# A change to a kernel

A Trainium2 kernel in raw Bass. Each change is traced through the code before it is run; then its result is given, and at the end why.

## The inputs

From the reference program:

~~~python
kernel_name = 'mk_flamingo_gated_d2_seqx_r4_80ee1b'
~~~

The reference program's inputs, by name, type and shape:

~~~text
x: float32 [64, 128, 256]
ctx_1024: float32 [64, 128, 256]
g_xattn: float32 [2]
g_ffn: float32 [2]
L0_xattn_wq1: float32 [16, 16, 16]
L0_xattn_wk1: float32 [16, 16, 16]
L0_xattn_wq2: float32 [16, 16, 16]
L0_xattn_wk2: float32 [16, 16, 16]
L0_xattn_wv: float32 [16, 16, 16]
L0_xattn_wo: float32 [256, 256]
L0_xattn_gain: float32 []
L0_ffn_w_gate: float32 [1024, 256]
L0_ffn_w_up: float32 [1024, 256]
L0_ffn_w_down: float32 [256, 1024]
L1_xattn_igate_kernel: float32 [768, 4]
L1_xattn_igate_bias: float32 [4]
L1_xattn_fgate_kernel: float32 [768, 4]
L1_xattn_fgate_bias: float32 [4]
L1_xattn_outnorm_scale: float32 [256]
L1_ffn_w1: float32 [1024, 256]
L1_ffn_b1: float32 [1024]
L1_ffn_w2: float32 [256, 1024]
L1_ffn_b2: float32 [256]
~~~

## The kernel

This version passes the check below. Parts that the changes do not touch are left out, as marked.

~~~python
from contextlib import ExitStack
import numpy as np
import concourse.bass as bass
from concourse import mybir
F32 = mybir.dt.float32
F32R = mybir.dt.float32r
BF16 = mybir.dt.bfloat16
ALU = mybir.AluOpType
ACT = mybir.ActivationFunctionType
AX = mybir.AxisListType
RMAX = bass.bass_isa.ReduceOp.max
P = 128
NSEQ = 64
D = 256
BANK = 512
ROUND = 1.5 * 2.0 ** 23
NH0 = 16
HD0 = D // NH0
NPAIR = NH0 // 2
SLOT = 64
KEY_SLOTS = 3
MROW = 3 * HD0
VPAD = 32
class Engine:
    def __init__(self, e):
        self.e, self.reached = e, {}
    def wait_ge(self, sem, value):
        if value > self.reached.get(sem.name, 0):
            self.e.wait_ge(sem, value)
            self.reached[sem.name] = value
class Shared:
    def __init__(self, nc, ctx, t):
        self.nc, self.ctx, self.t = nc, ctx, t
        self.psum = ctx.enter_context(nc.psum_tensor("psum", [P, 8, BANK], F32))
        self.x = self.sb("x_state", [P, NSEQ, D])
        self.ident = self.sb("ident", [P, P])
        self.ones = self.sb("ones", [P, P])
        self.amax = self.sb("amax", [P, NSEQ])
        self.gates = self.sb("gates", [P, 4])
        self.tanh_g = self.sb("tanh_g", [P, 4])
        self.stats = self.sb("norm_stats", [P, 2, 16, 6])
        self.work = self.sb("norm_work", [P, 3, 8])
        self.neg_mean = self.sb("norm_minus_mean", [P, NSEQ])
        self.rstd = self.sb("norm_rstd", [P, NSEQ])
        self.expo = self.sb("norm_minus_half", [P, 8])
        self.s = self.sems("", ("const_loaded", "gates_loaded", "gates_ready", "made", "out_written"))
        self.n = [self.sems(f"norm{k}_", ("moments", "steps", "rstd")) for k in range(4)]
        self.finished = None
        self.s_x = [self.sem(f"x_in{i}") for i in range(4)]
    def sb(self, name, shape, dt=F32):
        return self.ctx.enter_context(self.nc.sbuf_tensor(name, shape, dt))
    def sem(self, name):
        return self.ctx.enter_context(self.nc.semaphore(name))
    def sems(self, prefix, names):
        return {n: self.sem(prefix + n) for n in names}
# ... lines 56 to 60 left out
    def finish(self, w, k, g):
        e, n, size = w.e, self.n[k], self.GROUP[k]
        rows, i = slice(size * g, size * g + size), size * g % 16
        two = lambda c: (self.stats[:, k % 2, i:i + size, c], self.stats[:, k % 2, i:i + size, c + 3])
        var, total, apart = (self.work[:, j, 0:size] for j in range(3))
        w.wait_ge(self.s["made"], 2)
        w.wait_ge(n["moments"], size * g + size)
        if self.finished is not None:
            w.wait_ge(*self.finished)
        self.finished = (n["rstd"], g + 1)
        e.tensor_tensor(apart, *two(1), ALU.subtract).then_inc(n["steps"], 1)
        e.tensor_tensor(total, *two(1), ALU.add).then_inc(n["steps"], 1)
        e.tensor_tensor(var, *two(2), ALU.add).then_inc(n["steps"], 1)
        w.wait_ge(n["steps"], 8 * g + 1)
        e.tensor_tensor(apart, apart, apart, ALU.mult).then_inc(n["steps"], 1)
        w.wait_ge(n["steps"], 8 * g + 3)
        e.tensor_scalar(self.neg_mean[:, rows], total, -0.5, 1.0, ALU.mult, ALU.mult).then_inc(n["steps"], 1)
        e.tensor_scalar(var, var, 1.0 / D, 1e-5, ALU.mult, ALU.add).then_inc(n["steps"], 1)
        w.wait_ge(n["steps"], 8 * g + 4)
        e.tensor_scalar(apart, apart, 0.5, 0.5, ALU.mult, ALU.mult).then_inc(n["steps"], 1)
        w.wait_ge(n["steps"], 8 * g + 7)
        e.tensor_tensor(var, var, apart, ALU.add).then_inc(n["steps"], 1)
        w.wait_ge(n["steps"], 8 * g + 8)
        e.tensor_tensor(self.rstd[:, rows], var, self.expo[:, 0:size], ALU.pow).then_inc(n["rstd"], 1)
# ... lines 85 to 88 left out
    def normed(self, e, out, b):
        return e.tensor_scalar(out, self.x[:, b, :], self.neg_mean[:, b:b + 1], self.rstd[:, b:b + 1], ALU.add, ALU.mult)
def build(nc, t):
    with ExitStack() as ctx:
        sh = Shared(nc, ctx, t)
        with ExitStack() as ctx01:
            with nc.sbuf_tensor("k_stack", [P, KEY_SLOTS, 2, 2, 2, 2, 2, P], F32R) as keys:
# ... lines 96 to 102 stand in the diff
        with ExitStack() as own:
            a1 = Attention1(sh, own, f0, fw)
        with ExitStack() as own:
            f1 = Ffn1(sh, own, a1, fw)
        block = ctx.enter_context(nc.Block())
# ... lines 108 to 115 stand in the diff
        def _(e):
            w, s = Engine(e), sh.s
            e.dma_start(sh.gates[:, 0:2], t["g_xattn"][:].partition_broadcast(P)).then_inc(s["gates_loaded"], 16)
# ... lines 119 to 133 stand in the diff
        def _(e):
# ... lines 135 to 224 stand in the diff
        self.sq = sb("sq", [P, 2, D])
# ... lines 226 to 231 stand in the diff
            "st_pe", "exp", "o_pe", "o_sb", "b_pe", "div", "diff", "pool", "var", "n_t", "n_sb", "wo_pe", "x_new"))
        self.s_ctx = [sh.sem(f"a0_ctx{i}") for i in range(self.NC)]
        self.s_kdma = [sh.sem(f"a0_kdma{i}") for i in range(self.NK)]
# ... lines 235 to 241 stand in the diff
            e.dma_start(sh.x[:, rows, :], t["x"][rows].rearrange("b p d -> p b d")).then_inc(sh.s_x[g % 4], 16)
        def load_context(p):
            c = p % self.NC
            w.wait_ge(s["v_pe"], p - self.NC + 1)
            for h in range(2):
                e.dma_start(self.ctx_t[:, c, h, :, :],
                            t["ctx_t"][2 * p:2 * p + 2, P * h:P * h + P, :].rearrange("b d k -> d b k")).then_inc(self.s_ctx[c], 16)
        def stack_keys(p, r):
            k = p % self.NK
            w.wait_ge(s["k_lo"], 2 * p + r + 1)
            w.wait_ge(s["k_hi"], 2 * p + r + 1)
            w.wait_ge(s["one_rows"], 112)
            w.wait_ge(s["st_pe"], 8 * (p - self.NK + 1) - 1 + r)
            for j in range(2):
                for part, src in ((0, self.k_hi), (1, self.k_lo), (2, self.k_hi)):
                    row = SLOT * j + HD0 * part
                    e.dma_start(self.k_st[row:row + HD0, k, r].rearrange("e t w h s k -> e (t w) (h s k)").bitcast(F32),
                                src[SLOT * j:SLOT * j + SLOT, p % 2, r].rearrange("p h s k -> p (h s k)").bitcast(F32)
                                ).then_inc(self.s_kdma[k], 16)
        def max_rows(b):
            w.wait_ge(s["m_sb"], b + 1)
# ... lines 263 to 278 left out
        for tick in range(self.START, self.END):
            b, u = divmod(tick, 8)
            o, v = divmod(tick - 4, 8)
            if u == 0 and b % 8 == 0 and 0 <= b // 8 < 6:
                load_x(b // 8 + 2)
            if (tick + 26) % 16 == 0 and 2 <= (tick + 26) // 16 < NSEQ // 2:
                load_context((tick + 26) // 16)
            if (tick + 18) % 16 == 0 and 0 <= (tick + 18) // 16 < NSEQ // 2:
                stack_keys((tick + 18) // 16, 0)
            if (tick + 12) % 16 == 0 and 0 <= (tick + 12) // 16 < NSEQ // 2:
# ... lines 289 to 298 stand in the diff
            for h in range(2):
                r = e.matmul(psum[:, 5 + i, h * P:(h + 1) * P], self.wk[:, i, h, :], self.wq[:, i, h, :], start=True, stop=True)
            r.then_inc(s["fold_pe"], 1)
        w.wait_ge(s["prep"], self.FOLDED)
        def max_rows(b):
# ... lines 304 to 306 left out
            elif b + 3 < NSEQ:
                w.wait_ge(s["k_lo"], b + 5)
            else:
                w.wait_ge(s["m_sb"], b)
            e.transpose(psum[0:32, 6, 0:P], self.negm[:, b % 2].rearrange("p j w n -> p (j w n)"), ident[:, :]).then_inc(s["m_t"], 1)
        def keys(p):
            c = p % self.NC
            w.wait_ge(self.s_ctx[c], 32 * (p // self.NC + 1))
            if p == 1:
                w.wait_ge(s["k_lo"], 2)
            else:
                w.wait_ge(s["m_sb"], 2 * p - 3)
            w.wait_ge(s["q_st"], 4 * p - 2)
# ... lines 320 to 324 left out
        def values(p):
            c = p % self.NC
            w.wait_ge(s["prep"], self.FOLDED + 3)
            if p:
                w.wait_ge(s["m_sb"], 2 * p)
            else:
                w.wait_ge(s["k_lo"], 4)
            for i in range(2):
                for h in range(2):
                    o = i * D + h * P
                    r = e.matmul(psum[:, 6, o:o + P], self.ctx_t[:, c, h, i, :], self.wv[:, h, :], start=True, stop=True)
            r.then_inc(s["v_pe"], 1)
# ... lines 337 to 409 left out
        for tick in range(self.START, self.END):
            b, u = divmod(tick, 8)
            o, v = divmod(tick - 4, 8)
            if u % 2 == 0:
                if 0 <= b < NSEQ:
                    maxima(b, u // 2)
                if 0 <= tick - self.LAG - 4 < 8 * NSEQ:
                    weighted(*divmod((tick - self.LAG - 4) // 2, 4))
# ... lines 418 to 421 left out
            else:
                if 0 <= tick - self.LAG < 8 * NSEQ:
                    scores_t(*divmod((tick - self.LAG) // 2, 4))
# ... lines 425 to 430 left out
                if v == 7 and 0 <= o - 3 < NSEQ:
                    project(o - 3)
                if u == 5 and b % 2 and 0 <= b + 3 < NSEQ:
# ... lines 434 to 442 stand in the diff
        for i in range(self.NK):
            for j in range(2):
                r = SLOT * j + MROW
                e.dma_start(self.k_st[r:r + 2, i].rearrange("p r t w h s k -> p (r t w h s k)").bitcast(F32), self.ones_zeros).then_inc(s["one_rows"], 16)
        def k_high(p, r):
            w.wait_ge(s["k_pe"], p + 1)
            if p >= 2:
                self.k_landed(w, p - 2)
            e.activation(self.k_hi[:, p % 2, r].rearrange("p h s k -> p (h s k)"), psum[:, 6 + r, :], ACT.Copy).then_inc(s["k_hi"], 1)
        def values(p):
            w.wait_ge(s["v_pe"], p + 1)
            w.wait_ge(s["zeroed"], 2)
            w.wait_ge(s["o_pe"], 8 * (p - 1))
            e.activation(self.v_pad[:, p % 2].rearrange("p s h c -> p (s h) c")[:, :, 0:HD0],
                         psum[:, 6, :].rearrange("p (n e) -> p n e", e=HD0), ACT.Copy).then_inc(s["v_sb"], 1)
        def q_high(b):
            w.wait_ge(s["q_norm"], b + 1)
            w.wait_ge(s["prep"], 1)
            w.wait_ge(s["q_t"], 2 * b)
            e.activation(self.q_nat[:, :, 0:2 * HD0].rearrange("p h (r e) -> p h r e", r=2).bitcast(F32R),
                         self.xn[:, b % 2].rearrange("p (h e) -> p h e", e=HD0).unsqueeze(2).to_broadcast([P, NH0, 2, HD0]),
                         ACT.Copy).then_inc(s["q_hi"], 1)
        def q_stack(b, half):
            w.wait_ge(s["q_t"], 2 * b + half + 1)
            w.wait_ge(s["st_pe"], 4 * (b - self.NQ + 1))
            e.activation(self.q_st[:, b % self.NQ, 4 * half:4 * half + 4, :], psum[:, 7, :].rearrange("p (n t) -> p n t", n=4),
                         ACT.Copy).then_inc(s["q_st"], 1)
        def max_rows(b):
            w.wait_ge(s["m_t"], b + 1)
            w.wait_ge(self.s_mdma[b % 2], 32 * (b // 2))
            e.activation(self.m_row[:, b % 2, :], psum[0:32, 6, 0:P], ACT.Copy).then_inc(s["m_sb"], 1)
        def exponential(n, j):
            w.wait_ge(s["st_pe"], n + 1)
            w.wait_ge(s["o_pe"], n - 2)
            e.activation(self.prob[:, n % 3, j].rearrange("p n w t -> p (n w t)"), psum[:, 2 + j, :], ACT.Exp).then_inc(s["exp"], 1)
        def out_t(b, hf):
            w.wait_ge(s["o_pe"], 4 * b + 2 * hf + 2)
            w.wait_ge(s["b_pe"], 2 * b + hf - 1)
            e.activation(self.o_t[:, hf].rearrange("p u w t -> p (u w t)"), psum[:, 5, :], ACT.Copy).then_inc(s["o_sb"], 1)
        def normed_t(b):
            w.wait_ge(s["n_t"], b + 1)
            w.wait_ge(s["wo_pe"], b - 1)
            e.activation(self.o_nt[:, b % 2].rearrange("p h t -> p (h t)"), psum[:, 4, 0:D], ACT.Copy).then_inc(s["n_sb"], 1)
        for tick in range(self.START, self.END):
# ... lines 487 to 497 left out
            if u == 2:
                if 0 <= b - 1 < NSEQ:
                    max_rows(b - 1)
                if 0 <= b + 1 < NSEQ:
                    q_stack(b + 1, 0)
            if v == 0 and 0 <= o - 4 < NSEQ:
                normed_t(o - 4)
            if u == 4:
                if 0 <= b + 1 < NSEQ:
# ... lines 507 to 517 stand in the diff
            w.wait_ge(s["fold_pe"], i + 1)
            for h in range(2):
                for r in range(2):
                    rows, o = slice(SLOT * r, SLOT * r + SLOT), h * P + SLOT * r
                    e.tensor_scalar(self.fold[rows, h].rearrange("p (j e t w) -> p w j e t", j=2, t=2, w=2)[:, i],
                                    psum[rows, 5 + i, o:o + SLOT].rearrange("p (t j e) -> p j e t", t=2, j=2), 0.25, None, ALU.mult).then_inc(s["prep"], 1)
# ... lines 524 to 528 left out
        e.tensor_reduce(self.wv_mean[:, :, :], wvb, AX.X, ALU.add).then_inc(s["prep"], 1)
# ... lines 530 to 532 left out
        e.tensor_tensor(wvb, wvb, self.wv_mean[:, :, :].unsqueeze(3).to_broadcast([P, 2, 8, HD0]), ALU.subtract).then_inc(s["prep"], 1)
# ... lines 534 to 536 left out
        def rest_queries(b):
            w.wait_ge(s["q_hi"], b + 1)
            e.tensor_tensor(self.q_nat[:, :, 2 * HD0:3 * HD0].bitcast(F32R), self.xn[:, b % 2].rearrange("p (h e) -> p h e", e=HD0),
                            self.q_nat[:, :, 0:HD0], ALU.subtract).then_inc(s["q_lo"], 1)
        def rest_keys(p, r):
            flat = lambda z: z[:, p % 2, r].rearrange("p h s k -> p (h s k)")
            w.wait_ge(s["k_hi"], 2 * p + r + 1)
            e.tensor_tensor(flat(self.k_lo), psum[:, 6 + r, :], flat(self.k_hi).bitcast(F32),
                            ALU.subtract).then_inc(s["k_lo"], 1)
# ... lines 546 to 566 left out
        def variance(b):
            w.wait_ge(s["pool"], 4 * b + 1)
            e.tensor_reduce(self.var[:, b % 2], self.sq[:, b % 2].rearrange("p (h e) -> p h e", e=HD0), AX.X, ALU.add).then_inc(s["var"], 1)
        def add(b):
            w.wait_ge(s["wo_pe"], b + 1)
            w.wait_ge(s["prep"], self.FOLDED + 5)
            e.scalar_tensor_tensor(out=sh.x[:, b, :], in0=psum[:, 4, 0:D], scalar=self.gate4[:, 0:1], in1=sh.x[:, b, :],
                                   op0=ALU.mult, op1=ALU.add).then_inc(s["x_new"], 1)
        for tick in range(self.START, self.END):
# ... lines 576 to 584 left out
            if v == 4 and 0 <= o - 4 < NSEQ:
                add(o - 4)
# ... lines 587 to 594 left out
            if v == 7 and 0 <= o - 4 < NSEQ:
                w.wait_ge(s["x_new"], o - 3)
                sh.moments(w, 1, o - 4)
# ... lines 598 to 604 stand in the diff
        e.memset(self.v_pad[:, :, :, :, HD0:HD0 + 1], 1.0).then_inc(s["zeroed"], 1)
        e.memset(self.expo[:, :], -0.5).then_inc(s["zeroed"], 1)
        e.memset(self.eps16[:, :], HD0 * 1e-5).then_inc(s["zeroed"], 1)
        w.wait_ge(s["zeroed"], 4)
        sh.finish(w, 0, 0)
        def normed_queries(b):
            sh.wait_rstd(w, 0, b)
            w.wait_ge(s["q_lo"], b - 1)
            w.wait_ge(s["q_hi"], b - 1)
            sh.normed(e, self.xn[:, b % 2], b).then_inc(s["q_norm"], 1)
# ... lines 615 to 618 left out
        def normalise(b):
# ... lines 620 to 622 left out
            e.tensor_tensor(self.rs[:, i], self.var[:, i], self.eps16[:, :], ALU.add).then_inc(s["pool"], 1)
            w.wait_ge(s["pool"], 4 * b + 2)
            e.tensor_tensor(self.rs[:, i], self.rs[:, i], self.expo[:, :], ALU.pow).then_inc(s["pool"], 1)
            w.wait_ge(s["pool"], 4 * b + 3)
            e.tensor_tensor(uh, uh, self.rs[:, i].unsqueeze(2).to_broadcast([P, NH0, HD0]), ALU.mult).then_inc(s["pool"], 1)
# ... lines 628 to 634 stand in the diff
            if 0 <= b + 2 < NSEQ:
# ... lines 636 to 641 stand in the diff
    START, END = -16, NSEQ + 9
    def __init__(self, sh, ctx, a0, tw):
        self.sh, self.a0, self.tw = sh, a0, tw
        sb = lambda name, shape, dt=F32: ctx.enter_context(sh.nc.sbuf_tensor(name, shape, dt))
        self.xn = sb("f0_xn", [P, 16, D])
        self.amax = sb("f0_amax", [P, NSEQ])
        self.qscale = sb("f0_qscale", [P, NSEQ])
        self.s_gate = sb("f0_sgate", [P, NSEQ])
        self.s_up = sb("f0_sup", [P, NSEQ])
# ... lines 651 to 674 stand in the diff
                r = e.transpose(psum[:, 6, h * P:(h + 1) * P], self.xr[:, b % self.XR, h * P:(h + 1) * P], sh.ident[:, :])
            r.then_inc(s["xt_pe"], 1)
        def project(b, bank, weights):
            for h in range(2):
                for c in range(2):
                    r = e.matmul(psum[:, bank + h, :], self.xqt[:, b % 2, c, :], weights[:, c, h * BANK:(h + 1) * BANK], start=c == 0, stop=c == 1)
# ... lines 681 to 692 stand in the diff
                r = e.transpose(psum[:, 4 + i // 4, i % 4 * P:(i % 4 + 1) * P], self.hr[:, b % 2, i * P:(i + 1) * P], sh.ident[:, :])
            r.then_inc(s["ht_pe"], 1)
        def down(b):
            w.wait_ge(s["ht_sb"], b + 1)
            tw.wait_ready(w, 2)
            w.wait_ge(s["x_new"], b)
# ... lines 699 to 716 stand in the diff
            e.activation(self.xqt[:, b % 2].rearrange("p h t -> p (h t)"), psum[:, 6, 0:D], ACT.Copy, bias=-ROUND).then_inc(s["xt_sb"], 1)
        def silu(b):
            w.wait_ge(s["gate_pe"], b + 1)
            w.wait_ge(s["scaled"], 3 * (b // 8) + 3)
            w.wait_ge(s["hid"], b - 1)
            e.activation(self.gact[:, b % 2], psum[:, 0:2, :].rearrange("p j c -> p (j c)"), ACT.Silu,
                         scale=self.s_gate[:, b:b + 1]).then_inc(s["silu"], 1)
# ... lines 724 to 729 stand in the diff
            w.wait_ge(s["ht_pe"], b + 1)
# ... lines 731 to 737 stand in the diff
                silu(b)
            if 0 <= b - 5 < NSEQ:
# ... lines 740 to 748 stand in the diff
        def token_scale(g):
            rows, n = slice(8 * g, 8 * g + 8), self.SCALE * g
            w.wait_ge(s["scale"], n + 2)
            e.tensor_scalar(self.amax[:, rows], self.amax[:, rows], 1e-5, None, ALU.max).then_inc(s["scale"], 1)
            w.wait_ge(s["scale"], n + 3)
            e.reciprocal(self.qscale[:, rows], self.amax[:, rows]).then_inc(s["scale"], 1)
        def hidden(b):
# ... lines 756 to 761 stand in the diff
            w.wait_ge(s["hid"], b + 1)
            e.tensor_reduce(self.hmax[:, b:b + 1], self.hid[:, b % self.HS], AX.X, ALU.max, apply_absolute_value=True).then_inc(s["h_scale"], 1)
        def hidden_scale(q):
            c, n = slice(4 * q, 4 * q + 4), self.HSCALE * q
            w.wait_ge(s["h_scale"], n + 4)
            e.tensor_scalar(self.hmax[:, c], self.hmax[:, c], 1e-5, 1.0 / 127, ALU.max, ALU.mult).then_inc(s["h_scale"], 1)
            w.wait_ge(s["h_scale"], n + 5)
            e.reciprocal(self.hscale[:, c], self.hmax[:, c]).then_inc(s["h_scale"], 1)
        def add(b):
            w.wait_ge(s["down_pe"], b + 1)
# ... lines 772 to 782 stand in the diff
                if b % 4 == 3:
                    hidden_scale(b // 4)
            if 0 <= b - 7 < NSEQ:
                add(b - 7)
            if b % 4 == 0 and 0 <= b + 12 < NSEQ:
                token_max(b + 12)
                if b % 8 == 0:
                    token_scale((b + 12) // 8)
# ... lines 791 to 807 stand in the diff
        def quantise(b):
            w.wait_ge(s["scaled"], 3 * (b // 8) + 1)
            w.wait_ge(s["xt_pe"], b - self.XR + 1)
            e.tensor_scalar(self.xr[:, b % self.XR], self.xn[:, b % 16], self.qscale[:, b:b + 1], ROUND, ALU.mult, ALU.add).then_inc(s["xr"], 1)
# ... lines 812 to 819 stand in the diff
                token_scale((b + 7) // 8)
            if 0 <= b + 4 < NSEQ:
# ... lines 822 to 830 stand in the diff
    WIDE, INIT = 96, 8
    def __init__(self, sh, ctx, f0, fw):
        self.sh, self.f0, self.fw = sh, f0, fw
        NH, HD, GRP = self.NH, self.HD, self.GRP
        sb = lambda name, shape, dt=F32: ctx.enter_context(sh.nc.sbuf_tensor(name, shape, dt))
# ... lines 836 to 848 left out
        self.xn = sb("a1_xn", [P, 4, D])
# ... lines 850 to 872 left out
    def begin(self, w):
        w.wait_ge(self.f0.s["x_new"], NSEQ)
# ... lines 875 to 881 left out
    def sp(self, w):
        self.begin(w)
        sh, s, e, t, NH, GRP = self.sh, self.s, w.e, self.sh.t, self.NH, self.GRP
# ... lines 885 to 945 left out
    def pe(self, w):
        self.begin(w)
        sh, s, e, psum, NH, HD, GRP = self.sh, self.s, w.e, self.sh.psum, self.NH, self.HD, self.GRP
        def turn(g, i):
            j = 2 * g + i
            w.wait_ge(s["xn"], 2 * j + 2)
            if g < self.EARLY:
                bank = 2 * (g % 2) + i
                w.wait_ge(s["qt_sb"], j - 3)
            else:
                bank = 7
# ... lines 957 to 1001 left out
        def values(p):
            self.kt_landed(w, p)
            w.wait_ge(s["load"], 144)
            w.wait_ge(s["v_sb"], p)
            for b in range(2):
                for h in range(2):
                    o = (2 * b + h) * P
                    r = e.matmul(psum[:, 6, o:o + P], self.kt[:, p % 3, h, b, :], self.center[:, :], start=True, stop=True)
            r.then_inc(s["v_pe"], 1)
# ... lines 1011 to 1048 left out
    def act(self, w):
        self.begin(w)
        sh, s, e, psum, NH, HD, GRP = self.sh, self.s, w.e, self.sh.psum, self.NH, self.HD, self.GRP
        def turned(g, i):
            b, bank = GRP * g + 2 * i, 2 * (g % 2) + i if g < self.EARLY else 7
# ... lines 1054 to 1076 left out
        def values(p):
            w.wait_ge(s["v_pe"], p + 1)
            w.wait_ge(s["init"], self.INIT)
            w.wait_ge(s["n_pe"], p - 1)
            e.activation(self.v_aug[:, p % 2, :, 0:NH * (HD + 1)].rearrange("p b (n e) -> p b n e", n=NH)[:, :, :, 0:HD],
                         psum[:, 6, :].rearrange("p (b n e) -> p b n e", b=2, n=NH), ACT.Copy).then_inc(s["v_sb"], 1)
# ... lines 1083 to 1127 left out
    def dve(self, w):
        self.begin(w)
        sh, s, e, psum, NH, HD = self.sh, self.s, w.e, self.sh.psum, self.NH, self.HD
# ... lines 1131 to 1197 left out
        def scale(p):
# ... lines 1199 to 1206 left out
        def add(p):
            w.wait_ge(s["scaled"], p + 1)
            e.tensor_tensor(sh.x[:, 2 * p:2 * p + 2, :], sh.x[:, 2 * p:2 * p + 2, :], self.hn[:, p % 2], ALU.add).then_inc(s["x_new"], 1)
# ... lines 1210 to 1257 left out
        sh, s, e, NH = self.sh, self.s, w.e, self.NH
# ... lines 1259 to 1290 left out
class Ffn1Weights:
    MAX, ROW, SCALE, INV, ROUND = 2, 3, 4, 5, 7
    def __init__(self, sh):
        self.sh = sh
        self.wmax = sh.sb("f1_wmax", [P, 2])
        self.row = sh.sb("f1_wrow", [1, 2])
        self.sw, self.swi = sh.sb("f1_sw", [P, 2]), sh.sb("f1_swi", [P, 2])
        self.w32 = None
        self.s = sh.sems("f1_w_", ("load", "dve", "pe"))
    def load(self, w):
        t = self.sh.t
        w.e.dma_start(self.w32[0][:, :].rearrange("p (c n) -> p c n", c=2), t["w1_t"].rearrange("(c p) n -> p c n", p=P)).then_inc(self.s["load"], 16)
        w.e.dma_start(self.w32[1][:, :].rearrange("p (c n) -> p c n", c=8), t["w2_t"].rearrange("(c p) n -> p c n", p=P)).then_inc(self.s["load"], 16)
# ... lines 1304 to 1322 left out
    def dve_round(self, w, i):
        w.wait_ge(self.s["dve"], self.INV)
        w.e.tensor_scalar(self.w32[i][:, :], self.w32[i][:, :], self.swi[:, i:i + 1], ROUND, ALU.mult, ALU.add).then_inc(self.s["dve"], 1)
class Ffn1:
    H, NHT, CH, RING = 1024, 8, 512, 16
    NC = NSEQ * P // 512
# ... lines 1329 to 1332 left out
    def __init__(self, sh, ctx, a1, fw):
        self.sh, self.a1, self.fw = sh, a1, fw
        sb = lambda name, shape, dt=F32: ctx.enter_context(sh.nc.sbuf_tensor(name, shape, dt))
        CH, NHT = self.CH, self.NHT
        self.w16 = [sb("f1_w16_" + n, [P, 2048], BF16) for n in ("up", "down")]
# ... lines 1338 to 1351 left out
        with ExitStack() as first:
            self.xn = first.enter_context(sh.nc.sbuf_tensor("f1_xn", [P, 8, D], F32))
# ... lines 1354 to 1359 left out
    def begin(self, w):
        w.wait_ge(self.a1.s["x_new"], NSEQ // 2)
        w.wait_ge(self.a1.s["next_max"], NSEQ // 2)
        w.wait_ge(self.sh.n[3]["rstd"], NSEQ // 4)
# ... lines 1364 to 1373 left out
    def sp(self, w):
        self.begin(w)
        sh, s, e, t = self.sh, self.s, w.e, self.sh.t
        e.dma_start(self.b1[:, :], t["b1"][:, :]).then_inc(s["load"], 16)
        e.dma_start(self.b2[:, :], t["b2"][:].partition_broadcast(P)).then_inc(s["load"], 16)
        two = lambda v: self.gel[:, 2 * (v % half):2 * (v % half) + 2].rearrange("p u j t -> p (u j t)")
        half = self.RING // 2
        for v in range(self.OUT // 2):
            w.wait_ge(s["gelu"], 2 * v + 2)
            e.dma_start(t["g_scratch"][v], two(v)).then_inc(self.s_slot[v % half], 16)
        for p in range(self.NC):
            if p >= 2:
                rows = slice(4 * self.chunk(p - 2), 4 * self.chunk(p - 2) + 4)
                w.wait_ge(s["x_new"], 4 * p - 4)
                e.dma_start(t["out"][rows].rearrange("b p d -> p b d"), sh.x[:, rows, :]).then_inc(sh.s["out_written"], 16)
            for v in range(2 * p, min(2 * p + 2, self.OUT // 2)):
                w.wait_ge(s["hr"], 2 * v + 2)
                w.wait_ge(self.s_slot[v % half], 16 * (self.OUT // self.RING + v // half))
                e.dma_start(two(v), t["g_scratch"][v]).then_inc(self.s_slot[v % half], 16)
        for q in range(4 * self.NC - 8, 4 * self.NC, 2):
            rows = slice(4 * self.chunk(q // 4) + q % 4, 4 * self.chunk(q // 4) + q % 4 + 2)
            w.wait_ge(s["x_new"], q + 2)
            e.dma_start(t["out"][rows].rearrange("b p d -> p b d"), sh.x[:, rows, :]).then_inc(sh.s["out_written"], 16)
    def pe(self, w):
        self.begin(w)
        sh, s, e, psum, m1 = self.sh, self.s, w.e, self.sh.psum, self.m1
# ... lines 1400 to 1443 left out
    def act(self, w):
        self.begin(w)
        sh, s, e, psum = self.sh, self.s, w.e, self.sh.psum
# ... lines 1447 to 1449 left out
        def turned(j):
            w.wait_ge(s["xt_pe"], j + 1)
            e.activation(self.xqt[:, :, 2 * j:2 * j + 2, :], psum[:, 6 + j % 2, :].rearrange("p (h i t) -> p h i t", h=2, i=2), ACT.Copy,
                         bias=-ROUND).then_inc(s["xt_sb"], 1)
        def gelu(u):
# ... lines 1455 to 1459 left out
            for j in range(2):
                ht = 2 * (u % 4) + j
                r = e.activation(self.gel[:, u % self.RING, j], psum[:, 2 * (u % 3) + j, :], ACT.Gelu, scale=self.m1[:, 3:4],
                                 bias=self.b1[:, ht:ht + 1])
# ... lines 1464 to 1487 left out
    def dve(self, w):
        self.begin(w)
        sh, s, e, psum, m1 = self.sh, self.s, w.e, self.sh.psum, self.m1
# ... lines 1491 to 1499 left out
        def find_max(u):
            w.wait_ge(s["gelu"], u + 1)
            e.tensor_reduce(self.gmax[:, u:u + 1], self.gel[:, u % self.RING].rearrange("p j t -> p (j t)"), AX.X, ALU.max,
                            apply_absolute_value=True).then_inc(s["gmax"], 1)
# ... lines 1504 to 1509 left out
        def add(q):
# ... lines 1511 to 1551 left out
        sh, s, e = self.sh, self.s, w.e
# ... lines 1553 to 1618 left out
~~~

## The check

Each version is built for the chip and then run in the instruction-level simulator with its race detector on. The run must end, and the outputs must be finite and agree with the reference within bounds. A version can fail by a data race, a semaphore race, a deadlock, NaN or inf, wrong values, a read of memory that it has not written, or a refusal by the build. The simulator fills memory that was never written with NaN and refuses most reads of bytes that still belong to an earlier tile.

## Change 1, to the kernel above

~~~diff
--- before.py
+++ after.py
@@ -96,7 +96,7 @@
                 k_stack = keys
             tw = TernaryWeights(sh, ctx01)
             with ExitStack() as own:
-                a0 = Attention0(sh, own, k_stack, tw)
+                a0 = tw.a0 = Attention0(sh, own, k_stack)
             with ExitStack() as own:
                 f0 = Ffn0(sh, own, a0, tw)
         fw = Ffn1Weights(sh)
@@ -108,8 +108,9 @@
         @block.tensor
         def _(e):
             w = Engine(e)
-            a0.pe(w)
-            f0.pe(w)
+            ahead, rest = f0.pe(w)
+            a0.pe(w, ahead)
+            rest()
             a1.pe(w)
             f1.pe(w)
         @block.scalar
@@ -119,15 +120,17 @@
             e.dma_start(sh.gates[:, 2:4], t["g_ffn"][:].partition_broadcast(P)).then_inc(s["gates_loaded"], 16)
             w.wait_ge(s["gates_loaded"], 32)
             e.activation(sh.tanh_g[:, :], sh.gates[:, :], ACT.Tanh).then_inc(s["gates_ready"], 1)
-            a0.act(w)
-            f0.act(w)
+            ahead, rest = f0.act(w)
+            a0.act(w, ahead)
+            rest()
             a1.act(w)
             f1.act(w)
         @block.vector
         def _(e):
             w = Engine(e)
-            a0.dve(w)
-            f0.dve(w)
+            ahead, rest = f0.dve(w)
+            a0.dve(w, ahead)
+            rest()
             a1.dve(w)
             f1.dve(w)
         @block.gpsimd
@@ -135,90 +138,126 @@
             w, s = Engine(e), sh.s
             e.memset(sh.ones[:, :], 1.0).then_inc(s["made"], 1)
             e.memset(sh.expo[:, :], -0.5).then_inc(s["made"], 1)
-            a0.pool(w)
-            f0.pool(w)
+            ahead, rest = f0.pool(w)
+            a0.pool(w, ahead)
+            rest()
             a1.pool(w)
             f1.pool(w)
         @block.sync
         def _(e):
             w, s = Engine(e), sh.s
-            a0.sp(w)
+            a0.sp(w, f0.sp(w))
             a1.sp(w)
             f1.sp(w)
             w.wait_ge(s["out_written"], 16 * 18)
 class TernaryWeights:
-    W = 2048
-    MEAN, SCALE = 1, 2
-    BANK = 0
+    W, H = 2048, 1024
+    SLOT = 2 * 2 * 2 * 2 * 2 * P
+    MEANS, READY, DOWN_MEAN, DOWN_CLAMPED = 2, (8, 14), 16, 18
     def __init__(self, sh, ctx):
-        self.sh = sh
+        self.sh, self.a0 = sh, None
         sb = lambda name, shape, dt=F32: ctx.enter_context(sh.nc.sbuf_tensor(name, shape, dt))
-        w32 = sb("f0_w32", [P, 3, self.W])
-        self.magnitude = sb("f0_magnitude", [P, self.W])[:, :]
-        w16 = sb("f0_w16", [P, 3, self.W], BF16)
-        sb("keys_rest", [P, KEY_SLOTS * 32 * P - 5 * self.W - self.W // 2])
-        self.w32, self.w16 = [w32[:, i] for i in range(3)], [w16[:, i] for i in range(3)]
-        self.sum, self.mean, self.scale = sb("f0_wsum", [P, 3]), sb("f0_wmean", [P, 3]), sb("f0_wscale", [P, 3])
+        w32_down = sb("f0_w32_down", [P, self.W])
+        w16 = sb("f0_w16", [P, 2, self.W], BF16)
+        w16_down = sb("f0_w16_down", [P, self.W], BF16)
+        self.hqt = sb("f0_hqt", [P, 2, 8, P], BF16)
+        self.hmax, self.hscale, self.s_down = (sb("f0_" + n, [P, NSEQ]) for n in ("hmax", "hscale", "sdown"))
+        sb("f0_slot1_rest", [P, self.SLOT - self.W // 2 - 1024 - 3 * NSEQ])
+        w32 = sb("f0_w32", [P, 2, self.W])
+        self.w32 = [w32[:, 0], w32[:, 1], w32_down[:, :]]
+        self.w16 = [w16[:, 0], w16[:, 1], w16_down[:, :]]
+        self.sum, self.mean, self.scale = sb("f0_wsum", [P, 2, 3]), sb("f0_wmean", [P, 3]), sb("f0_wscale", [P, 3])
         self.s_load = [sh.sem("f0_load_" + n) for n in ("gate", "up", "down")]
-        self.s = sh.sems("f0_w_", ("sum", "pe", "dve", "round"))
+        self.s = sh.sems("f0_w_", ("sum", "pe", "dve", "act"))
+    def half(self, weights, i, h):
+        return weights[i][:, h * self.H:(h + 1) * self.H]
     def load(self, w, i):
         name, tiles = (("w_gate_t", 2), ("w_up_t", 2), ("w_down_t", 8))[i]
+        w.wait_ge(self.a0.s["st_pe"], 8 * (NSEQ // 2 - (2 if i < 2 else 1)))
         w.e.dma_start(self.w32[i].rearrange("p (c n) -> p c n", c=tiles),
                       self.sh.t[name].rearrange("(c p) n -> p c n", p=P)).then_inc(self.s_load[i], 16)
-    def act_sum(self, w, i):
+    def dve_sum(self, w, i, h):
         w.wait_ge(self.s_load[i], 16)
-        w.wait_ge(self.s["sum"], i)
-        w.e.activation(self.magnitude, self.w32[i], ACT.Abs, accum_out=self.sum[:, i:i + 1]).then_inc(self.s["sum"], 1)
-    def pe_means(self, w, bank):
-        w.wait_ge(self.s["sum"], 3)
+        w.e.tensor_reduce(self.sum[:, h, i:i + 1], self.half(self.w32, i, h), AX.X, ALU.add, apply_absolute_value=True).then_inc(self.s["sum"], 1)
+    def act_sum_down(self, w, h):
+        w.wait_ge(self.s_load[2], 16)
+        w.wait_ge(self.a0.s["st_pe"], 4 * NSEQ)
+        w.e.activation(self.half(self.w16, 2, h), self.half(self.w32, 2, h), ACT.Abs, accum_out=self.sum[:, h, 2:3]).then_inc(self.s["act"], 1)
+    def pe_means(self, w, down, bank):
+        c = slice(2, 3) if down else slice(0, 2)
+        if down:
+            w.wait_ge(self.s["act"], 2)
+        else:
+            w.wait_ge(self.s["sum"], 4)
+            w.wait_ge(self.a0.s["max"], 4 * NSEQ)
         w.wait_ge(self.sh.s["made"], 1)
-        w.e.matmul(self.sh.psum[:, bank, 0:3], self.sh.ones[:, :], self.sum[:, :], start=True, stop=True).then_inc(self.s["pe"], 1)
-    def dve_means(self, w, bank):
-        w.wait_ge(self.s["pe"], 1)
-        w.e.tensor_scalar(self.mean[:, :], self.sh.psum[:, bank, 0:3], 1.0 / (256 * 1024), 1e-5, ALU.mult,
-                          ALU.max).then_inc(self.s["dve"], 1)
-        w.wait_ge(self.s["dve"], self.MEAN)
-        w.e.reciprocal(self.scale[:, :], self.mean[:, :]).then_inc(self.s["dve"], 1)
-    def act_round(self, w, i):
-        w.wait_ge(self.s["dve"], self.SCALE)
-        w.e.activation(self.w32[i], self.w32[i], ACT.Copy, scale=self.scale[:, i:i + 1], bias=ROUND).then_inc(self.s["round"], 1)
-    def dve_ternary(self, w, i):
-        w.wait_ge(self.s["round"], i + 1)
-        w.e.tensor_scalar(self.w32[i], self.w32[i], ROUND - 1, ROUND + 1, ALU.max, ALU.min).then_inc(self.s["dve"], 1)
-        w.wait_ge(self.s["dve"], self.SCALE + 2 * i + 1)
-        w.e.tensor_scalar(self.w16[i], self.w32[i], ROUND, None, ALU.subtract).then_inc(self.s["dve"], 1)
+        for h in range(2):
+            r = w.e.matmul(self.sh.psum[:, bank, c], self.sh.ones[:, :], self.sum[:, h, c], start=h == 0, stop=h == 1)
+        r.then_inc(self.s["pe"], 1)
+    def dve_means(self, w, down, bank):
+        c = slice(2, 3) if down else slice(0, 2)
+        n = self.READY[1] if down else 0
+        w.wait_ge(self.s["pe"], 1 + down)
+        w.e.tensor_scalar(self.mean[:, c], self.sh.psum[:, bank, c], 1.0 / (256 * 1024), 1e-5, ALU.mult, ALU.max).then_inc(self.s["dve"], 1)
+        w.wait_ge(self.s["dve"], n + 1)
+        w.e.reciprocal(self.scale[:, c], self.mean[:, c]).then_inc(self.s["dve"], 1)
+    def dve_round(self, w, i, h):
+        w.wait_ge(self.s["dve"], self.MEANS)
+        z = self.half(self.w32, i, h)
+        w.e.tensor_scalar(z, z, self.scale[:, i:i + 1], ROUND, ALU.mult, ALU.add).then_inc(self.s["dve"], 1)
+    def dve_clamp(self, w, i, h):
+        w.wait_ge(self.s["dve"], self.MEANS + 6 * i + h + 1)
+        z = self.half(self.w32, i, h)
+        w.e.tensor_scalar(z, z, ROUND - 1, ROUND + 1, ALU.max, ALU.min).then_inc(self.s["dve"], 1)
+    def dve_ternary(self, w, i, h):
+        w.wait_ge(self.s["dve"], self.MEANS + 6 * i + h + 3)
+        w.wait_ge(self.a0.s["st_pe"], 8 * (NSEQ // 2 - 1))
+        w.e.tensor_scalar(self.half(self.w16, i, h), self.half(self.w32, i, h), ROUND, None, ALU.subtract).then_inc(self.s["dve"], 1)
+    def act_round_down(self, w, h):
+        w.wait_ge(self.s["dve"], self.DOWN_MEAN)
+        z = self.half(self.w32, 2, h)
+        w.e.activation(z, z, ACT.Copy, scale=self.scale[:, 2:3], bias=ROUND).then_inc(self.s["act"], 1)
+    def dve_clamp_down(self, w, h):
+        w.wait_ge(self.s["act"], 2 + h + 1)
+        z = self.half(self.w32, 2, h)
+        w.e.tensor_scalar(z, z, ROUND - 1, ROUND + 1, ALU.max, ALU.min).then_inc(self.s["dve"], 1)
+    def act_ternary_down(self, w, h):
+        w.wait_ge(self.s["dve"], self.DOWN_MEAN + h + 1)
+        w.e.activation(self.half(self.w16, 2, h), self.half(self.w32, 2, h), ACT.Copy, bias=-ROUND).then_inc(self.s["act"], 1)
     def wait_ready(self, w, i):
-        w.wait_ge(self.s["dve"], self.SCALE + 2 * i + 2)
+        if i < 2:
+            w.wait_ge(self.s["dve"], self.READY[i])
+        else:
+            w.wait_ge(self.s["act"], 6)
 class Attention0:
     NQ, NK, NC = 4, KEY_SLOTS, 2
     FOLDED = 1 + 8
     START, END = -24, 8 * NSEQ + 52
     LAG = 16
-    def __init__(self, sh, ctx, k_stack, tw):
-        self.sh, self.tw, self.k_st = sh, tw, k_stack
+    def __init__(self, sh, ctx, k_stack):
+        self.sh, self.k_st = sh, k_stack
         sb = lambda name, shape, dt=F32: ctx.enter_context(sh.nc.sbuf_tensor(name, shape, dt))
         self.wq = sb("wq_bd", [P, 2, 2, P])
         self.wk = sb("wk_bd", [P, 2, 2, P])
         self.fold = sb("fold", [P, 2, P])
         self.wv = sb("wv_bd", [P, 2, P])
         self.wv_mean = sb("wv_mean", [P, 2, 8])
+        self.ctx_t = sb("ctx_t", [P, self.NC, 2, 2, P])
+        self.k_hi = sb("k_hi", [P, 2, 2, 2, 2, P], F32R)
+        self.k_lo = sb("k_lo", [P, 2, 2, 2, 2, P], F32R)
+        self.q_nat = sb("q_nat", [P, NH0, SLOT])
+        self.xn = sb("xn", [P, 2, D])
+        self.q_st = sb("q_stack", [P, self.NQ, NPAIR, P], F32R)
+        self.v_pad = sb("v_pad", [P, 2, 2, NH0, VPAD])
+        self.prob = sb("exp_t", [P, 3, 2, 2, 2, P])
+        self.o_t = sb("o_t", [P, 2, 2, 2, P])
         self.wo = sb("wo", [P, 2, D])
         self.gain = sb("gain", [P, 1])
         self.gate4 = sb("gate4", [P, 1])
         self.expo = sb("minus_half", [P, NH0])
         self.eps16 = sb("eps16", [P, NH0])
-        self.ctx_t = sb("ctx_t", [P, self.NC, 2, 2, P])
-        self.k_hi = sb("k_hi", [P, 2, 2, 2, 2, P], F32R)
-        self.k_lo = sb("k_lo", [P, 2, 2, 2, 2, P], F32R)
-        self.q_st = sb("q_stack", [P, self.NQ, NPAIR, P], F32R)
-        self.q_nat = sb("q_nat", [P, NH0, SLOT])
-        self.xn = sb("xn", [P, 2, D])
-        self.v_pad = sb("v_pad", [P, 2, 2, NH0, VPAD])
         self.negm = sb("neg_max", [P, 2, 2, 2, NPAIR])
         self.m_row = sb("max_rows", [32, 2, P])
-        self.prob = sb("exp_t", [P, 3, 2, 2, 2, P])
-        self.ones_zeros = sh.x[0:2, 48:64, :].rearrange("p b d -> p (b d)")
-        self.o_t = sb("o_t", [P, 2, 2, 2, P])
         self.z_inv = sb("z_inv", [P, 2, 2, NH0])
         self.u12 = sb("u12", [P, 2, 4, 2, 4 * HD0])
         self.u = sb("u", [P, 2, D])
@@ -226,6 +265,7 @@
         self.var = sb("var", [P, 2, NH0])
         self.rs = sb("rs", [P, 2, NH0])
         self.o_nt = sb("o_nt", [P, 2, 2, P])
+        self.ones_zeros = sh.x[0:2, 48:64, :].rearrange("p b d -> p (b d)")
         self.s = sh.sems("a0_", (
             "wqk", "w_loaded", "zeroed", "prep", "one_rows", "fold_pe", "q_norm", "q_hi", "q_lo",
             "q_t", "q_st", "k_pe", "k_hi", "k_lo", "v_pe", "v_sb", "s_pe", "max", "m_t", "m_sb",
@@ -235,7 +275,18 @@
         self.s_mdma = [sh.sem(f"a0_mdma{i}") for i in range(2)]
     def k_landed(self, w, p):
         w.wait_ge(self.s_kdma[p % self.NK], 192 * (p // self.NK + 1))
-    def sp(self, w):
+    def early_free(self, w):
+        s = self.s
+        w.wait_ge(s["q_t"], 2 * NSEQ)
+        w.wait_ge(s["q_lo"], NSEQ)
+        w.wait_ge(s["v_pe"], NSEQ // 2)
+        for p in range(NSEQ // 2 - self.NK, NSEQ // 2):
+            self.k_landed(w, p)
+    def late_free(self, w):
+        w.wait_ge(self.s["st_pe"], 4 * NSEQ)
+        w.wait_ge(self.s["o_pe"], 4 * NSEQ)
+        w.wait_ge(self.s["b_pe"], 2 * NSEQ)
+    def sp(self, w, ahead):
         sh, s, e, t = self.sh, self.s, w.e, self.sh.t
         def load_x(g):
             rows = slice(8 * g, 8 * g + 8)
@@ -289,10 +340,8 @@
                 stack_keys((tick + 12) // 16, 1)
             if u == 3 and 1 <= b <= NSEQ:
                 max_rows(b - 1)
-        w.wait_ge(s["st_pe"], 4 * NSEQ)
-        for i in range(3):
-            self.tw.load(w, i)
-    def pe(self, w):
+            ahead(tick)
+    def pe(self, w, ahead):
         sh, s, e, psum, ident = self.sh, self.s, w.e, self.sh.psum, self.sh.ident
         w.wait_ge(s["wqk"], 64)
         for i in range(2):
@@ -434,9 +483,8 @@
                     keys((b + 3) // 2)
                 if u == 5 and b % 2 == 0 and 0 <= b < NSEQ:
                     values(b // 2)
-        w.wait_ge(s["exp"], 8 * NSEQ)
-        self.tw.pe_means(w, self.tw.BANK)
-    def act(self, w):
+            ahead(tick)
+    def act(self, w, ahead):
         sh, s, e, psum = self.sh, self.s, w.e, self.sh.psum
         e.dma_start(self.ones_zeros, sh.t["one_rows"][:, :]).then_inc(s["one_rows"], 16)
         w.wait_ge(s["one_rows"], 16)
@@ -507,11 +555,8 @@
                     q_stack(b + 1, 1)
             if u == 6 and b % 2 == 0 and 0 <= b < NSEQ:
                 values(b // 2)
-        for i in range(3):
-            self.tw.act_sum(w, i)
-        for i in range(3):
-            self.tw.act_round(w, i)
-    def dve(self, w):
+            ahead(tick)
+    def dve(self, w, ahead):
         sh, s, e, psum = self.sh, self.s, w.e, self.sh.psum
         e.memset(self.q_nat[:, :, :], 0.0).then_inc(s["prep"], 1)
         for i in range(2):
@@ -598,7 +643,8 @@
             if u == 5 and 8 <= b + 10 < NSEQ:
                 sh.wait_x(w, (b + 10) // 8)
                 sh.moments(w, 0, b + 10)
-    def pool(self, w):
+            ahead(tick)
+    def pool(self, w, ahead):
         sh, s, e = self.sh, self.s, w.e
         e.memset(self.v_pad[:, :, :, :, :], 0.0).then_inc(s["zeroed"], 1)
         w.wait_ge(s["zeroed"], 1)
@@ -628,7 +674,7 @@
         for b in range(-3, NSEQ + 5):
             if 8 <= b + 9 < NSEQ and (b + 10) % 8 == 0:
                 sh.finish(w, 0, (b + 9) // 8)
-            if 0 <= b - 5 < NSEQ and (b - 4) % 8 == 0:
+            if 0 <= b - 5 < NSEQ - 8 and (b - 4) % 8 == 0:
                 sh.finish(w, 1, (b - 5) // 8)
             if 0 <= b - 3 < NSEQ:
                 square(b - 3)
@@ -636,6 +682,7 @@
                 normed_queries(b + 2)
             if 0 <= b - 3 < NSEQ:
                 normalise(b - 3)
+            ahead(b)
 class Ffn0:
     H, NHT, HS = 1024, 8, 8
     XR = 4
@@ -651,24 +698,26 @@
         self.xr = sb("f0_xr", [P, self.XR, D])
         self.xqt = sb("f0_xqt", [P, 2, 2, P], BF16)
         self.gact = sb("f0_act", [P, 2, self.H])
+        sb("f0_rest", [P, 528])
         self.hid = sb("f0_hid", [P, self.HS, self.H])
-        self.hmax = sb("f0_hmax", [P, NSEQ])
-        self.hscale = sb("f0_hscale", [P, NSEQ])
-        self.s_down = sb("f0_sdown", [P, NSEQ])
         self.hr = sb("f0_hr", [P, 2, self.H])
-        self.hqt = sb("f0_hqt", [P, 2, self.NHT, P], BF16)
+        self.hmax, self.hscale, self.s_down, self.hqt = tw.hmax, tw.hscale, tw.s_down, tw.hqt
         self.s = sh.sems("f0_", ("xn", "scale", "scaled", "xr", "xt_pe", "xt_sb", "gate_pe", "up_pe", "silu", "hid", "h_scale",
                                  "s_down", "hr", "ht_pe", "ht_sb", "down_pe", "x_new"))
     SCALE, HSCALE = 4, 6
-    def begin(self, w):
-        w.wait_ge(self.a0.s["x_new"], NSEQ)
+    PE_AHEAD = {526: -2, 528: -1, 530: 0, 533: 1, 536: 2, 541: 3}
+    ACT_AHEAD = {528: -2, 530: -1, 531: 0, 534: 1, 537: 2, 541: 3}
+    DVE_AHEAD = {516: -12, 517: -8, 531: -4, 532: 0, 537: 1, 540: 2, 545: 3}
+    POOL_AHEAD = {62: range(-16, -11), 63: range(-11, -8), 64: range(-8, -1), 65: range(-1, 0), 66: range(0, 1), 67: range(1, 2)}
+    def sp(self, w):
+        return lambda tick: self.tw.load(w, (500, 508, 516).index(tick)) if tick in (500, 508, 516) else None
     def pe(self, w):
-        self.begin(w)
-        sh, s, e, psum, tw = self.sh, self.s, w.e, self.sh.psum, self.tw
+        sh, s, e, psum, tw, a0 = self.sh, self.s, w.e, self.sh.psum, self.tw, self.a0
         wg = tw.w16[0].rearrange("p (c n) -> p c n", c=2)
         wu = tw.w16[1].rearrange("p (c n) -> p c n", c=2)
         wd = tw.w16[2].rearrange("p (c n) -> p c n", c=self.NHT)
         def turn_x(b):
+            w.wait_ge(a0.s["m_sb"], NSEQ)
             w.wait_ge(s["xr"], b + 1)
             w.wait_ge(s["xt_sb"], b)
             for h in range(2):
@@ -681,12 +730,15 @@
             return r
         def gate_up(b):
             w.wait_ge(s["xt_sb"], b + 1)
-            tw.wait_ready(w, 1)
+            tw.wait_ready(w, 0)
             w.wait_ge(s["silu"], b)
             project(b, 0, wg).then_inc(s["gate_pe"], 1)
+            tw.wait_ready(w, 1)
+            w.wait_ge(a0.s["exp"], 8 * NSEQ)
             w.wait_ge(s["hid"], b)
             project(b, 2, wu).then_inc(s["up_pe"], 1)
         def turn_h(b):
+            w.wait_ge(a0.s["x_new"], NSEQ)
             w.wait_ge(s["hr"], b + 1)
             w.wait_ge(s["ht_sb"], b)
             for i in range(self.NHT):
@@ -699,18 +751,28 @@
             for n in range(self.NHT):
                 r = e.matmul(psum[:, 7, 0:D], self.hqt[:, b % 2, n, :], wd[:, n, :], start=n == 0, stop=n == self.NHT - 1)
             r.then_inc(s["down_pe"], 1)
-        for b in range(self.START, self.END):
+        def step(b):
             if 0 <= b < NSEQ:
                 gate_up(b)
+            if b == 2:
+                tw.pe_means(w, 1, 7)
             if 0 <= b - 7 < NSEQ:
                 down(b - 7)
             if 0 <= b + 2 < NSEQ:
                 turn_x(b + 2)
             if 0 <= b - 6 < NSEQ:
                 turn_h(b - 6)
+        def ahead(tick):
+            if tick == 517:
+                tw.pe_means(w, 0, 0)
+            if tick in self.PE_AHEAD:
+                step(self.PE_AHEAD[tick])
+        def rest():
+            for b in range(max(self.PE_AHEAD.values()) + 1, self.END):
+                step(b)
+        return ahead, rest
     def act(self, w):
-        self.begin(w)
-        sh, s, e, psum = self.sh, self.s, w.e, self.sh.psum
+        sh, s, e, psum, tw, a0 = self.sh, self.s, w.e, self.sh.psum, self.tw, self.a0
         def x_turned(b):
             w.wait_ge(s["xt_pe"], b + 1)
             w.wait_ge(s["up_pe"], b - 1)
@@ -724,6 +786,7 @@
         def requantise(b):
             w.wait_ge(s["h_scale"], self.HSCALE * (b // 4 + 1))
             w.wait_ge(s["ht_pe"], b - 1)
+            a0.late_free(w)
             e.activation(self.hr[:, b % 2], self.hid[:, b % self.HS], ACT.Copy, scale=self.hscale[:, b:b + 1],
                          bias=ROUND).then_inc(s["hr"], 1)
         def h_turned(b):
@@ -731,7 +794,7 @@
             w.wait_ge(s["down_pe"], b - 1)
             e.activation(self.hqt[:, b % 2].rearrange("p n t -> p (n t)"), psum[:, 4:6, :].rearrange("p j c -> p (j c)"), ACT.Copy,
                          bias=-ROUND).then_inc(s["ht_sb"], 1)
-        for b in range(self.START, self.END):
+        def step(b):
             if 0 <= b - 7 < NSEQ:
                 h_turned(b - 7)
             if 0 <= b < NSEQ:
@@ -740,9 +803,23 @@
                 requantise(b - 5)
             if 0 <= b + 2 < NSEQ:
                 x_turned(b + 2)
+            if b in (0, 1):
+                tw.act_sum_down(w, b)
+            if b == 4:
+                tw.act_round_down(w, 0)
+                tw.act_round_down(w, 1)
+            if b == 6:
+                tw.act_ternary_down(w, 0)
+                tw.act_ternary_down(w, 1)
+        def ahead(tick):
+            if tick in self.ACT_AHEAD:
+                step(self.ACT_AHEAD[tick])
+        def rest():
+            for b in range(max(self.ACT_AHEAD.values()) + 1, self.END):
+                step(b)
+        return ahead, rest
     def dve(self, w):
-        self.begin(w)
-        sh, s, e, psum, tw = self.sh, self.s, w.e, self.sh.psum, self.tw
+        sh, s, e, psum, tw, a0 = self.sh, self.s, w.e, self.sh.psum, self.tw, self.a0
         def token_max(b):
             w.wait_ge(s["xn"], b + 4)
             e.tensor_reduce(self.amax[:, b:b + 4], self.xn[:, b % 16:b % 16 + 4], AX.X, ALU.max, apply_absolute_value=True).then_inc(s["scale"], 1)
@@ -756,6 +833,7 @@
             w.wait_ge(s["silu"], b + 1)
             w.wait_ge(s["up_pe"], b + 1)
             w.wait_ge(s["hr"], b - self.HS + 1)
+            a0.late_free(w)
             e.scalar_tensor_tensor(out=self.hid[:, b % self.HS], in0=psum[:, 2:4, :].rearrange("p j c -> p (j c)"), scalar=self.s_up[:, b:b + 1],
                                    in1=self.gact[:, b % 2], op0=ALU.mult, op1=ALU.mult).then_inc(s["hid"], 1)
         def hidden_max(b):
@@ -772,11 +850,7 @@
             w.wait_ge(s["s_down"], b // 4 + 1)
             e.scalar_tensor_tensor(out=sh.x[:, b, :], in0=psum[:, 7, 0:D], scalar=self.s_down[:, b:b + 1], in1=sh.x[:, b, :],
                                    op0=ALU.mult, op1=ALU.add).then_inc(s["x_new"], 1)
-        tw.dve_means(w, tw.BANK)
-        for b in range(self.START, self.END):
-            if b == -3:
-                for i in range(3):
-                    tw.dve_ternary(w, i)
+        def step(b):
             if 0 <= b < NSEQ:
                 hidden(b)
                 hidden_max(b)
@@ -791,17 +865,36 @@
             if 0 <= b - 8 < NSEQ:
                 w.wait_ge(s["x_new"], b - 7)
                 sh.moments(w, 2, b - 8)
+            if b == 3:
+                tw.dve_means(w, 1, 7)
+            if b == 5:
+                tw.dve_clamp_down(w, 0)
+                tw.dve_clamp_down(w, 1)
+        def ahead(tick):
+            if 512 <= tick < 516:
+                tw.dve_sum(w, *divmod(tick - 512, 2))
+            if tick == 518:
+                tw.dve_means(w, 0, 0)
+            if 519 <= tick < 531:
+                i, n = divmod(tick - 519, 6)
+                (tw.dve_round, tw.dve_clamp, tw.dve_ternary)[n // 2](w, i, n % 2)
+            if tick in self.DVE_AHEAD:
+                step(self.DVE_AHEAD[tick])
+        def rest():
+            for b in range(max(self.DVE_AHEAD.values()) + 1, self.END):
+                step(b)
+        return ahead, rest
     def pool(self, w):
-        self.begin(w)
         sh, s, e, tw = self.sh, self.s, w.e, self.tw
         def normalise(b):
             sh.wait_rstd(w, 1, b)
+            self.a0.early_free(w)
             w.wait_ge(s["xr"], b - 15)
             sh.normed(e, self.xn[:, b % 16], b).then_inc(s["xn"], 1)
         def token_scale(g):
             rows = slice(8 * g, 8 * g + 8)
             w.wait_ge(s["scale"], self.SCALE * (g + 1))
-            w.wait_ge(tw.s["dve"], tw.MEAN)
+            w.wait_ge(tw.s["dve"], tw.MEANS)
             e.tensor_scalar(self.qscale[:, rows], self.qscale[:, rows], 127.0, 1.0, ALU.mult, ALU.mult).then_inc(s["scaled"], 1)
             e.tensor_scalar(self.s_gate[:, rows], self.amax[:, rows], tw.mean[:, 0:1], 1.0 / 127, ALU.mult, ALU.mult).then_inc(s["scaled"], 1)
             e.tensor_scalar(self.s_up[:, rows], self.amax[:, rows], tw.mean[:, 1:2], 1.0 / 127, ALU.mult, ALU.mult).then_inc(s["scaled"], 1)
@@ -812,8 +905,9 @@
         def hidden_scale(q):
             c = slice(4 * q, 4 * q + 4)
             w.wait_ge(s["h_scale"], self.HSCALE * (q + 1))
+            w.wait_ge(tw.s["dve"], tw.DOWN_MEAN)
             e.tensor_scalar(self.s_down[:, c], self.hmax[:, c], tw.mean[:, 2:3], sh.tanh_g[:, 2:3], ALU.mult, ALU.mult).then_inc(s["s_down"], 1)
-        for b in range(self.START, self.END):
+        def step(b):
             if 0 <= b + 16 < NSEQ:
                 normalise(b + 16)
             if b % 8 == 1 and 0 <= b + 7 < NSEQ:
@@ -822,9 +916,18 @@
                 quantise(b + 4)
             if b % 4 == 1 and 0 <= b - 5 < NSEQ:
                 hidden_scale((b - 5) // 4)
+            if b == 10:
+                sh.finish(w, 1, NSEQ // 8 - 1)
             if b % 8 == 1 and b >= 17:
                 sh.finish(w, 2, (b - 17) // 8)
-        sh.finish(w, 2, NSEQ // 8 - 1)
+        def ahead(b):
+            for n in self.POOL_AHEAD.get(b, ()):
+                step(n)
+        def rest():
+            for b in range(max(self.POOL_AHEAD[67]) + 1, self.END):
+                step(b)
+            sh.finish(w, 2, NSEQ // 8 - 1)
+        return ahead, rest
 class Attention1:
     NH, HD, GRP, EARLY = 4, 64, 4, 12
     NP = NSEQ // 2
~~~

### Trace

1. Hunks in order.
 - `build`: `f0.<engine>(w)` now returns hooks. Each Attention0 loop calls `ahead(...)`, and `rest()` follows on every engine but SP.
 - `TernaryWeights`: re-laid over the freed `k_stack`; sums, rounding and clamping split into halves; semaphore `round` becomes `act`.
 - `Attention0`: allocation order changed; `early_free` and `late_free` added.
 - `sp/pe/act/dve/pool` of Attention0: tails replaced by `ahead`; `sh.finish(w, 1, 7)` moves to Ffn0 pool step 10.
 - `Ffn0`: `begin` removed; per-bank and per-buffer waits added; `hmax`, `hscale`, `s_down`, `hqt` move into the key region; tick tables added.

2. Key region in fp32 words per partition: one slot is 4096, three are 12288. `w32_down` is 0–2048 and `w16` 2048–4096, so slot 0. `w16_down` is 4096–5120, `hqt` 5120–6144, the three 64-word tiles reach 6336, and the filler 4096-1024-1024-192 ends at 8192, so slot 1. `w32` is 8192–12288, slot 2. Last users: p=29 in slot 2, p=30 in slot 0, p=31 in slot 1.

3. Are slots overwritten too soon? Loads 0 and 1 wait `st_pe` 8*(32-2)=240, which covers p=0..29 at 8 each. Load 2 waits 248, covering p=30. `dve_ternary` writes `w16` in slot 0 after 248. `act_sum_down` writes `w16_down` after 256. `hqt` is written in ACT step 7, after that wait on the same engine. `hmax` follows `hidden`, which calls `late_free` (256). The Trainium skill says MATMULs complete in program order, so earlier reads of a slot are covered by the later count.

4. Ffn0 over Attention0, words from the common base. Attention0: weights to 1552, `ctx_t` 2576, `k_hi` 4624, `k_lo` 6672, `q_nat` 7696, `xn` 8208, `q_st` 12304, `v_pad` 14352, `prob` 17424, `o_t` 18448, then `wo` and others. Ffn0: `xn` 4096, four scale tiles 4352, `xr` 5376, `xqt` 5632, `gact` 7680, filler 528 to 8208, `hid` 16400, `hr` 18448. Both boundaries land exactly, and `wo` onward is untouched.

5. Is the early part free? Pool `normalise` calls `early_free`: `q_t` 128 ends `q_nat` reads, `q_lo` 64 ends `xn` reads and `q_nat` writes, `v_pe` 32 ends `ctx_t` and `wv`, and `k_landed` for p=29,30,31 ends the DMA reads of `k_hi`/`k_lo`. Writers of `amax`, `xr`, `xqt` and `gact` all come after `xn` through semaphores. For the late part, `hidden` and `requantise` wait 256, 256 and 128 for `q_st`, `v_pad`/`prob` and `o_t`.

6. PSUM. Banks 0–1: `pe_means` waits `max` 256 before any Ffn0 write. Banks 2–3: `exp` 512, two per n. Banks 4–5: `turn_h` waits `x_new` 64. Bank 6: `turn_x` waits `m_sb` 64, later on ACT than `values(31)`. Bank 7: the mean matmul follows the last scores on PE, which needed `q_st`. `down(0)` waits `act` 6, hence after `dve_means` has read bank 7. The bank `b_pe` uses is in left-out lines, so its separation is not shown.

7. Counters. `dve`: means 1–2; i=0 round 3–4, clamp 5–6, ternary 7–8; i=1 to 14; down mean 15–16; down clamp 17–18. `dve_clamp` waits 3+h for i=0, `dve_ternary` 5+h, and `READY` is (8, 14); all agree. `act`: sums 1–2, rounds 3–4, ternary 5–6; `dve_clamp_down` waits 3+h and `wait_ready(2)` waits 6. Each semaphore has a single incrementing engine.

8. Can SP stall? Tick 500 waits `st_pe` 240: n=239 is issued at PE tick 495 for block 59, whose `max_rows` ran at SP tick 483. Tick 516 waits 248, PE tick 511, block 61, SP tick 499. `max_rows(63)` is at 515, ahead of that load. DVE sums at 512–515 need only loads from 500 and 508.

9. Can the pool hook stall DVE? DVE 516 `token_max(0)` needs `xn` 4, from pool iteration 62. DVE 517 needs 8, from iteration 63, whose `normalise(60)` must already precede `project(60)` at PE tick 515. Iteration 64 runs step -7: `token_scale(0)` wants `scale` 4 (DVE 517) and `dve` 2 (DVE 518, PE 517). Neither waits on iteration 64. DVE 532 needs `xn` 16 from iteration 65, after block 62, due by tick 531.

10. PE 530 `gate_up(0)` needs `dve` 14, issued by DVE 530, and `xt_sb` 1 from ACT 528; `turn_x(2)` needs `xr` 3 (iteration 64) and `xt_sb` 2 (ACT 530). PE 533 `gate_up(1)` needs `hid` 1, and DVE 532 needs `b_pe` 128. Does `b_pe` for block 63 come after PE 533? `weighted(63,3)` is at tick 530. The issue lines for `b_pe`, `out_t` and `div` are left out, so this cycle cannot be shown; the hook runs last in its tick, which leaves ticks 531–533 for it.

11. Later trips: PE 536 `turn_x(4)` needs `xr` 5 (iteration 66, after block 63's variance, due by 539 on DVE). DVE 537 needs only `up_pe` 2 from PE 533, so it moves on. PE 541 needs `hid` 3 from DVE 540, which needs `up_pe` 3 from PE 536. `rest()` starts at 4, or 2 on the pool, with no step skipped or doubled.

12. Moved `finish(w, 1, 7)`: it waits `moments` 64, issued at DVE tick 547. Its first reader is `normalise(56)` at step 40. The pool loop's last remaining one is b=60, g=6, so the chain through `finished` stays in build order. Removed `begin`: `sh.x` reads in `normalise` go through `wait_rstd` for set 1, whose moments wait `x_new`.

13. Values: halves add through `start=h == 0, stop=h == 1` on disjoint `sum` columns. `tensor_scalar` multiply then add replaces one fused rounding, so only near-ties could move. The ACT bf16 scratch output is discarded; the Trainium skill says the accumulator adds fp32 results. Operands sit in SBUF or PSUM legally.

14. Weighing: no printed line yields a fault. The riskiest new access is `hid` over `q_st`/`v_pad`/`prob`, closed by `a0.late_free(w)`. The remaining risk is a slot cycle around ticks 532–533 in unseen lines. The forecast is a pass.

Verdict before the run: it passes the check (chance of passing: 77 in 100).

### Result

The version passed the check. It also gave the right result on a Trainium2 chip.

## Why change 1 passed

A near version deadlocked:

~~~text
DeadlockException: Deadlock detected!
simulate(): machine quiescent with 47 timeline(s) still parked — deadlock:
  core 0 I-14000: parked on SemWait { wait: SyncWait { sync_type: semaphore, id: 150, ant_name: Some("a0_o_pe"), wait_mode: sem_ge_imm, wait_value: Some(252), wait_reg: None }, receive_overhead_ns: 4 }
  core 0 I-17824: parked on SemWait { wait: SyncWait { sync_type: semaphore, id: 152, ant_name: Some("a0_b_pe"), wait_mode: sem_ge_imm, wait_value: Some(126), wait_reg: None }, receive_overhead_ns: 7 }
[cut]
~~~

From that version to this one:

~~~diff
--- before.py
+++ after.py
@@ -706,8 +706,8 @@
                                  "s_down", "hr", "ht_pe", "ht_sb", "down_pe", "x_new"))
     SCALE, HSCALE = 4, 6
-    PE_AHEAD = {521: -2, 523: -1, 530: 0, 533: 1, 536: 2, 541: 3}
-    ACT_AHEAD = {525: -2, 526: -1, 531: 0, 534: 1, 537: 2, 541: 3}
+    PE_AHEAD = {526: -2, 528: -1, 530: 0, 533: 1, 536: 2, 541: 3}
+    ACT_AHEAD = {528: -2, 530: -1, 531: 0, 534: 1, 537: 2, 541: 3}
     DVE_AHEAD = {516: -12, 517: -8, 531: -4, 532: 0, 537: 1, 540: 2, 545: 3}
-    POOL_AHEAD = {62: range(-16, -11), 63: range(-11, -8), 64: range(-8, -7), 65: range(-7, -2), 66: range(-2, 0), 67: range(0, 2)}
+    POOL_AHEAD = {62: range(-16, -11), 63: range(-11, -8), 64: range(-8, -1), 65: range(-1, 0), 66: range(0, 1), 67: range(1, 2)}
     def sp(self, w):
         return lambda tick: self.tw.load(w, (500, 508, 516).index(tick)) if tick in (500, 508, 516) else None
~~~

The fragile place is `turn_x(0)` on PE. It waits `xr` 1, which Pool produces in step -4, and the hook for that step runs after `normalise(b - 3)`. PE also feeds those blocks, so PE must not park before it has issued what Pool still needs.

In the near version PE ran `turn_x(0)` at tick 521, and step -4 lay in Pool iteration 65, behind block 62. `weighted(62,3)` is at PE tick 16+4+502 = 522, one tick too late. The message fits: `a0_o_pe` 252 = 4*62+2+2 is the wait of `out_t(62, 1)`. `a0_b_pe` 126 = 2*63 is the second half of block 62; its waiter is likely in left-out lines. The cut message does not show PE parked on `xr`; that follows from the code.

In the passing version `64: range(-8, -1)` puts `quantise(0)` to `quantise(2)` behind block 61 only, whose `weighted(61,3)` is at tick 514. `PE_AHEAD = {526: -2, 528: -1,` puts the waits after tick 522. `65: range(-1, 0)` gives `turn_x(3)`, PE tick 533, its `xr` 4 behind block 62 instead of block 63. Neither half of the edit alone was run. The rule is from the code: on an in-order engine a wait may not precede work that its producer needs.

The trace in hindsight. The forecast was right. Step 9 came nearest to deciding it: it closed the Pool and DVE side and saw that iteration 64 depends only on earlier work. The exact risk, PE tick 526 waiting `xr` 1, was never traced; step 10 began only at PE tick 530, with `gate_up(0)` and `turn_x(2)`, and step 14 named the `hid` overlay as riskiest.

Step 11 is false in "DVE 537 needs only `up_pe` 2": `hidden(1)` also waits `silu` 2, from ACT tick 534, besides `late_free`.

Step 6 (`b_pe` bank), step 9 ("due by tick 531"), step 10 (`b_pe`, `out_t`, `div`) and step 11 ("due by 539") rested on left-out lines. The pass settles these doubts for the simulated run: no cycle around ticks 532 to 533 and no reported bank conflict.

To carry over. When a later stage's steps are interleaved into an earlier stage's loops by tick tables, check for each in-order engine that the tick of a new wait comes after the work on that engine which the wait's producer still needs.
